# A change to a kernel

A Trainium2 kernel in raw Bass. Each change is traced through the code before it is run; then its result is given, and at the end why.

## The inputs

The reference program's inputs, by name, type and shape:

~~~text
x: float32 [2, 512, 128]
ctx_1024: float32 [2, 77, 128]
mask_Bx1xSxS2_if1: int32 [2, 1, 512, 77]
g_xattn: float32 [4]
g_ffn: float32 [4]
L0_xattn_Wq: float32 [128, 128]
L0_xattn_bq: float32 [128]
L0_xattn_Wo: float32 [128, 128]
L0_xattn_bo: float32 [128]
L0_ffn_w1: float32 [128, 512]
L0_ffn_b1: float32 [512]
L0_ffn_w2: float32 [512, 128]
L0_ffn_b2: float32 [128]
L1_xattn_Wq: float32 [128, 128]
L1_xattn_bq: float32 [128]
L1_xattn_Wk: float32 [128, 8]
L1_xattn_bk: float32 [8]
L1_xattn_Wv: float32 [128, 8]
L1_xattn_bv: float32 [8]
L1_xattn_Wo: float32 [128, 128]
L1_xattn_bo: float32 [128]
L1_ffn_gate_w: float32 [16, 128]
L1_ffn_w_gate_up: float32 [16, 128, 128]
L1_ffn_w_down: float32 [16, 64, 128]
L1_ffn_shared_w_gate: float32 [352, 128]
L1_ffn_shared_w_up: float32 [352, 128]
L1_ffn_shared_w_down: float32 [128, 352]
L1_ffn_shared_gate_w: float32 [1, 128]
L2_xattn_wq: float32 [128, 128]
L2_xattn_bq: float32 [128]
L2_xattn_wk: float32 [128, 128]
L2_xattn_bk: float32 [128]
L2_xattn_wv: float32 [128, 128]
L2_xattn_bv: float32 [128]
L2_xattn_wo: float32 [128, 128]
L2_xattn_bo: float32 [128]
L2_ffn_router_w: float32 [32, 128]
L2_ffn_router_b: float32 [32]
L2_ffn_weights1: float32 [32, 128, 32]
L2_ffn_bias1: float32 [32, 32]
L2_ffn_weights2: float32 [32, 32, 128]
L2_ffn_bias2: float32 [32, 128]
L3_xattn_Wq: float32 [128, 128]
L3_xattn_Wk: float32 [128, 128]
L3_xattn_Wv: float32 [128, 128]
L3_xattn_gru_wi: float32 [384, 128]
L3_xattn_gru_wh: float32 [384, 128]
L3_xattn_gru_bi: float32 [384]
L3_xattn_gru_bh: float32 [384]
L3_xattn_slot_norm_w: float32 [128]
L3_xattn_input_norm_w: float32 [128]
L3_ffn_rhs: float32 [128, 128]
~~~

## The kernel

This version passes the check below. Parts that the changes do not touch are left out, as marked.

~~~python
from contextlib import ExitStack
import numpy as np
import concourse.bass as bass
from concourse import mybir
ALU = mybir.AluOpType
ACT = mybir.ActivationFunctionType
AX = mybir.AxisListType
F32 = mybir.dt.float32
F32R = mybir.dt.float32r
BF16 = mybir.dt.bfloat16
I32 = mybir.dt.int32
P = 128
B = 2
S = 512
D = 128
T = S // P
# ... lines 17 to 39 left out
ROUND = 1.5 * 2.0 ** 23
# ... lines 41 to 59 left out
    at, out = 0, {}
# ... lines 61 to 83 left out
SHARED = len(SHC)
# ... lines 85 to 88 left out
        self.key, self.us, self.after = key, us, after
        self.engine, self.phase, self.half, self.args = key[0], key[1], key[2], key[3:]
        self.later, self.left, self.end = 0.0, us, None
def all_steps():
    steps = {}
    def chain(b):
        def step(phase, *args, after=(), then=None, **takes):
            previous = list(after)
            for engine, us in takes.items():
                key = engine, phase, b, *args
                steps[key] = Step(key, us, previous + (then or {}).get(engine, []))
                previous = [key]
# ... lines 101 to 107 left out
def prepare_steps(step):
    at = of(PREPARATION)
    step("keys_in", 0, pe=0.3, act=0.3, dve=1.66, pool=1.7)
    step("mask_parts", dve=0.9)
    step("masks", after=[at("dve", "mask_parts")], pe=0.87, act=0.96)
    for layer in range(3):
        before = [at("dve", "values_in", layer - 1)] if layer else [at("dve", "keys_in", 0)]
        step("values_in", layer, then={"dve": before}, pe=1.4, dve=1.25)
    for layer in (1, 2):
        step("keys_in", layer, after=[at("pe", "keys_in", layer - 1)], then={"dve": [at("dve", "keys_in", layer - 1)]},
             pe=0.3, act=0.33, dve=1.22, pool=1.7)
    step("out_bias", act=0.1)
    step("out_bias", pe=0.67)
    step("out_bias", after=[at("act", "out_bias"), at("pe", "out_bias")], dve=1.7)
    step("slots_in", 0, act=2.0, dve=2.6)
    step("slots_in", 1, after=[at("dve", "slots_in", 0)], pe=0.25, act=0.3)
    step("slots_in", 2, after=[at("act", "slots_in", 1)], pe=0.55, act=0.55)
    step("slots_in", 2, dve=1.13)
    step("slots_in", 3, after=[at("act", "slots_in", 2)], pe=2.8, act=1.0)
    step("slots_in", 3, after=[at("pe", "slots_in", 3)], dve=0.3)
    step("slots_in", 4, after=[at("dve", "slots_in", 2)], pe=0.55, act=0.45)
    step("slots_in", 4, after=[at("pe", "slots_in", 4)], dve=0.2)
def half_steps(b, step):
    at, prepared = of(b), of(PREPARATION)
    def in_order(engine, phase, *args):
        return [at(engine, phase, *args[:-1], args[-1] - 1)] if args[-1] else []
    def norm(stage, after=()):
        for h in range(2):
            step("norm", stage, h, after=list(after) + in_order("dve", "norm", stage, h),
                 then={"pool": in_order("pool", "norm", stage, h)}, dve=0.62, pool=0.9)
        if stage < 7:
# ... lines 139 to 147 stand in the diff
        step(phase, c, after=after + in_order("pe", phase, c), pe=0.9 if c else 1.12,
             **({"act": 0.5} if (phase, c) == ("down2", chunks - 1) else {}))
    def attention(stage, layer):
        bias(stage)
        turn(stage)
        step("query", layer, after=[at("act", "turn", stage)], then={"act": [prepared("act", "keys_in", 0)]},
             pe=0.86, act=0.58, dve=0.65)
        for t in range(T):
            ready = [at("act", "query", layer), prepared("dve", "keys_in", layer)]
            if not layer:
                ready.append(prepared("dve", "mask_parts"))
            step("maxima", layer, t, after=ready + in_order("pe", "maxima", layer, t),
                 then={"dve": in_order("dve", "maxima", layer, t)}, pe=0.25 if layer else 0.88, dve=1.53)
        step("max_rows", layer, after=[at("dve", "maxima", layer, T - 1)], pe=0.45, act=0.5)
        for j in range(NJ):
            ready = [at("act", "max_rows", layer), at("dve", "query", layer), prepared("pool", "keys_in", layer)]
            if not layer:
                ready.append(prepared("act", "masks"))
            step("scores", layer, j, after=ready + in_order("pe", "scores", layer, j), pe=0.95 if layer else 1.95, act=1.95)
        for j in range(NJ):
            evicted = {"act": 0.5} if j == NJ - 1 else {}
            for phase, made in (("sums", 0), ("values", layer)):
                step(phase, layer, j, after=[at("act", "scores", layer, j), prepared("dve", "values_in", made)]
                     + in_order("pe", phase, layer, j), pe=0.86, **evicted)
        step("sum_rows", layer, after=[at("act", "sums", layer, NJ - 1)], pe=0.44, dve=0.92)
        step("spread", layer, after=[at("dve", "sum_rows", layer)], then={"dve": [at("act", "values", layer, NJ - 1)]},
             pe=0.44, dve=0.6)
        step("project", stage, layer, after=[at("dve", "spread", layer)], then={"dve": [at("pool", "bias", stage)]},
             pe=0.88, dve=0.65)
        norm(stage + 1, [at("dve", "project", stage, layer)])
    norm(0)
    attention(0, 0)
    bias(1)
    turn(1)
    for m in range(C0):
        step("hidden0", m, after=[at("act", "turn", 1)] + in_order("pe", "hidden0", m), pe=0.86,
             **{"act" if m % 2 else "dve": 0.62})
        down("down0", m, C0, [at("act" if m % 2 else "dve", "hidden0", m)])
    step("back", 1, after=[at("pe", "down0", C0 - 1), at("pool", "bias", 1)], dve=0.65)
    norm(2, [at("dve", "back", 1)])
    attention(2, 1)
    turn(3)
    step("gates1", after=[at("act", "turn", 3)], pe=0.92, dve=3.0, act=0.2)
    step("weights_turn", after=[at("act", "gates1")], dve=1.97, pe=0.43, act=0.5)
    for k in range(PIECES):
        step("gate", k, after=[at("act", "turn", 3)] + in_order("pe", "gate", k),
             then={"act": in_order("act", "gate", k) + ([at("dve", "up", k - 2)] if k > 1 else [])}, pe=0.86, act=0.5)
        step("up", k, after=[at("act", "turn", 3)] + in_order("pe", "up", k),
             then={"dve": in_order("dve", "up", k) + [at("act", "gate", k)]}, pe=0.86, dve=0.6)
# ... lines 197 to 199 left out
    for c in range(C1):
        step("weigh", c, after=[at("act", "weights_turn"), prepared("act", "slots_in", 0)] + in_order("pe", "weigh", c),
             then={"dve": [at("dve", "up", SHARED + c)]}, pe=0.22, dve=0.6)
        down("down1", c, C1, [at("dve", "weigh", c)])
    step("back", 3, after=[at("pe", "down1", C1 - 1)], dve=0.65)
    norm(4, [at("dve", "back_shared"), at("dve", "back", 3)])
    attention(4, 2)
    turn(5)
    step("router", after=[at("act", "turn", 5)], pe=0.92, dve=1.74)
    step("choice_turn", after=[at("dve", "router")], pe=0.43, act=0.5, dve=0.33)
    for c in range(C2):
        step("hidden2", c, after=[at("act", "turn", 5)] + in_order("pe", "hidden2", c), pe=0.86)
# ... lines 212 to 216 left out
    norm(6, [at("dve", "back", 5)])
    step("slot_rows", after=[at("pe", "down2", C2)], pool=0.4)
    for it in range(ITERS):
        new = [at("dve", "gru_end", it - 1) if it else at("dve", "norm_end", 6, 1)]
        step("square", it, after=new, act=1.1, pool=1.2)
        step("slots_turn", it, after=new, pe=0.44, act=0.5)
        step("slot_products", it, after=[at("act", "slots_turn", it), prepared("dve", "slots_in", 3)],
             then={"dve": [at("pool", "square", it)]}, pe=0.92, dve=0.39)
        step("slot_scores", it, after=[at("dve", "slot_products", it)], then={"act": [at("pool", "slot_rows")]},
             pe=0.44, dve=0.6, act=0.6)
        for i in range(3):
            reader = "act" if i < 2 else "dve"
            step("hidden", it, i, after=[at("act", "slots_turn", it), prepared("act", "slots_in", 4)]
                 + in_order("pe", "hidden", it, i), then={"act": in_order("act", "hidden", it, i)}, pe=0.89,
                 **{reader: 0.54 if i < 2 else 0.6})
        step("slot_inverse", it, after=[at("act", "slot_scores", it), prepared("act", "slots_in", 3)], dve=0.5)
        for t in range(T):
            step("gru", it, t, after=[at("dve", "slot_inverse", it)] + in_order("pe", "gru", it, t),
# ... lines 235 to 242 stand in the diff
    step("quantised", after=[at("dve", "turn", 7), prepared("dve", "slots_in", 4)], pe=0.25, dve=1.83)
def schedule():
    steps = all_steps()
    for b, tenths in LATER.items():
# ... lines 247 to 256 left out
    banks = BankTurn()
    drained, fillers, tiled = {}, {}, "whole"
# ... lines 259 to 276 left out
        _, at, st = best
# ... lines 278 to 313 left out
        bank = self.deal([("idle", None)], drained)[0][0][1]
# ... lines 315 to 317 left out
        for name, bank in dealt:
# ... lines 319 to 323 left out
def units_of(phase, b, args):
    if phase == "keys_in":
        return [(("k", *args), "act")]
    if phase == "values_in":
        return [(("v", *args, j), "dve") for j in range(NJ)]
    if phase == "masks":
        return [(("mask_t", i), "act") for i in range(B)]
    if phase == "slots_in":
        return [[], [(("pn_t",), "act")], [(("kproj",), "act"), (("vproj",), "act")],
# ... lines 333 to 339 stand in the diff
        return [(("p", args[0], b, args[1], g), "act") for g in range(LANES)]
    if phase in OF_CHUNKS:
        return [((OF_CHUNKS[phase], args[0], b), "act")] if args[1] == 0 else []
    if phase == "hidden0":
# ... lines 344 to 354 left out
    if phase == "gru":
        return [(("u", args[0], b, args[1]), "dve")]
    one = {"query": ("q", "dve"), "max_rows": ("max_t", "act"), "sum_rows": ("sum_t", "dve"), "spread": ("inv", "dve"),
           "out_bias": ("obias", "dve"), "gates1": ("gates1", "dve"), "weights_turn": ("comb_t", "act"),
# ... lines 359 to 378 left out
class Banks:
    def __init__(self, psum, filled, drained):
        self.psum, self.filled, self.drained = psum, filled, drained
        self.bank_of, self.before, self.filled_at, self.drained_at = {}, {}, {}, {}
        for phase, b, args in ORDERS["pe"]:
# ... lines 384 to 395 left out
    def bank(self, *name):
        return self.psum[:, self.bank_of[name], :]
    def full(self, *name):
        return self.filled, self.filled_at[name]
    def emptied(self, *name):
        return self.drained_at[name]
# ... lines 402 to 405 left out
def program(nc, a, out):
    with ExitStack() as ctx:
        def sb(name, shape, dt=F32):
            return ctx.enter_context(nc.sbuf_tensor(name, shape, dt))
# ... lines 410 to 444 left out
        def half(name):
            lo, hi = halves_at[name]
            return halves[:, lo:hi]
        ident = const("ident")
# ... lines 449 to 454 stand in the diff
        mask_t = sb("mask_t", [CTX, B, S], BF16)
        gain = sb("gain", [P, 8])
        gbias = sb("gbias", [P, 4, D])
        k_t = sb("k_t", [P, 3, B, CTX])
# ... lines 459 to 483 left out
        mv = sb("mv", [P, B, T, 2])
        nw = sb("nw", [P, B, 3, T])
        xn = sb("xn", [P, B, T, D])
        xn_t = sb("xn_t", [P, B, S])
# ... lines 488 to 495 left out
        wide = sb("wide", [P, B, max(C1 + len(SHC), LANES * NJ), S])
# ... lines 497 to 505 left out
        slots = xn
        pv_t, sum_t = q_u, xn_t
        lhs_q = nothot_t
# ... lines 509 to 516 left out
        tr, tz, nn, kept = by_tile(wide[:, :, 7, :]), by_tile(wide[:, :, 8, :]), by_tile(xn_t), by_tile(q_u)
# ... lines 518 to 525 left out
        drained = {"act": sem("bank_drained_by_act"), "dve": sem("bank_drained_by_dve")}
# ... lines 527 to 529 left out
        dve_step = sem("dve_step")
        pool_step = sem("pool_step")
        act_step = sem("act_step")
# ... lines 533 to 543 left out
        def per_half(name):
            return [sem(f"{name}_{b}") for b in range(B)]
        var_ready = per_half("var_ready")
        xn_rstd_ready = per_half("xn_rstd_ready")
        xn_ready = per_half("xn_ready")
        q_hi_ready = per_half("q_hi_ready")
        rinv_ready = per_half("rinv_ready")
        bias_added = per_half("bias_added")
        gap_ready = per_half("gap_ready")
        second_ready = per_half("second_ready")
        comb_ready = per_half("comb_ready")
        hot_ready = per_half("hot_ready")
        nothot_ready = per_half("nothot_ready")
        sq_ready = per_half("sq_ready")
        rstd_ready = per_half("rstd_ready")
        nmax_ready = per_half("nmax_ready")
        vw_ready = per_half("vw_ready")
        slot_rows_ready = per_half("slot_rows_ready")
# ... lines 562 to 567 stand in the diff
        stored = sem("stored")
        banks = Banks(psum, filled, drained)
        BIASED = {0: 0, 1: 1, 2: 2, 4: 3}
        GAIN_OF = [0, 4, 1, 5, 2, 6, 3, 7]
        block = ctx.enter_context(nc.Block())
        @block.sync
        def _(sp):
# ... lines 575 to 604 left out
            for b in range(B):
                sp.wait_ge(*banks.full("out", 1, b))
# ... lines 607 to 617 left out
        def _(pool):
            G = nc.gpsimd
            steps = [0]
            def link(ins):
                steps[0] += 1
                ins.then_inc(pool_step, 1)
                pool.wait_ge(pool_step, steps[0])
            def norm(b, stage, h):
                tiles = slice(2 * h, 2 * h + 2)
                pool.wait_ge(var_ready[b], 2 * stage + h + 1)
                link(G.tensor_scalar(nw[:, b, 0, tiles], mv[:, b, tiles, 1], LN_EPS, None, ALU.add))
                G.tensor_tensor(nw[:, b, 2, tiles], nw[:, b, 0, tiles], minus_half[:, tiles], ALU.pow)\
                 .then_inc(xn_rstd_ready[b], 1)
            def bias(b, stage):
                if stage == 0:
                    pool.wait_ge(*banks.emptied("obias", PREPARATION))
                pool.wait_ge(xn_ready[b], T * (stage + 1))
                G.tensor_tensor(x[:, b, :, :], x[:, b, :, :],
                                gbias[:, BIASED[stage]:BIASED[stage] + 1, :].broadcast_to([P, T, D]),
                                ALU.add).then_inc(bias_added[b], 1)
            def keys_in(b, layer):
                pool.wait_ge(k_parts, layer + 1)
                spread_keys(G, layer, k_lo, keys_lo, keys_lo_ready)
            def slot_rows(b):
                pool.wait_ge(*banks.full("y", 5, b))
                G.memset(ex[:, b, :], RMS_EPS).then_inc(slot_rows_ready[b], 1)
            def square(b, it):
                pool.wait_ge(sq_ready[b], it + 1)
# ... lines 646 to 652 stand in the diff
            G.memset(minus_half[:, :], -0.5)
            G.memset(keys_hi[:, :, :, GK:GKP].bitcast(F32), 0.0)
            G.memset(keys_lo[:, :, :, GK:GKP].bitcast(F32), 0.0)
            G.memset(minus_max[:, GK:GKP].bitcast(F32), 0.0)
            G.memset(vproj[:, :, CTX:KEYS], 0.0)
            G.memset(ctx_4[:, :, GK:GKP], 0.0)
            G.memset(mx[:, :, :, :], 0.0).then_inc(consts_made, 1)
# ... lines 660 to 666 stand in the diff
        def _(pe):
            def start_unit(*name):
                if banks.reused(*name):
                    pe.wait_ge(*banks.free(*name))
                return banks.bank(*name)
# ... lines 672 to 679 left out
            def keys_in(b, layer):
# ... lines 681 to 685 left out
            def values_in(b, layer):
# ... lines 687 to 695 left out
            def out_bias(b):
# ... lines 697 to 703 left out
            def masks(b):
# ... lines 705 to 710 left out
            def slots_in(b, i):
# ... lines 712 to 744 left out
            def turn(b, stage):
# ... lines 746 to 748 left out
                for t in range(T):
                    pe.wait_ge(xn_ready[b], T * stage + t + 1)
                    last = nc.tensor.transpose(bk[:, t * P:(t + 1) * P], (y if stage == 7 else xn)[:, b, t, :], ident)
                last.then_inc(filled, 1)
            def query(b, layer):
                bk = start_unit("q", layer, b)
                pe.wait_ge(*banks.emptied("xn_t", 2 * layer, b))
                mm(bk, w(f"attn{layer}", "wq")[:, 0:D], xn_t[:, b, :]).then_inc(filled, 1)
# ... lines 757 to 849 left out
            def hidden0(b, m):
                bk = start_unit("h0", b, m)
                if m == 0:
                    pe.wait_ge(loaded["ffn0"], 16)
                    pe.wait_ge(*banks.emptied("xn_t", 1, b))
                mm(bk, w("ffn0", "w1")[:, m * P:(m + 1) * P], xn_t[:, b, :]).then_inc(filled, 1)
            def down0(b, m):
                add_chunk(partial(m, "out", 1, b), w("ffn0", "w2"), m, P, "h0", m, b, m == C0 - 1)
            def gates1(b):
                bk = start_unit("gates1", b)
                pe.wait_ge(loaded["ffn1"], 16)
                pe.wait_ge(*banks.emptied("xn_t", 3, b))
# ... lines 862 to 865 left out
            def first_product(name, shared_weights, weights, b, k):
                bk = start_unit(name, b, k)
                if k == 0:
                    pe.wait_ge(loaded["ffn1"], 16)
                    pe.wait_ge(*banks.emptied("xn_t", 3, b))
# ... lines 871 to 894 left out
            def router(b):
                bk = start_unit("router", b)
                pe.wait_ge(loaded["ffn2"], 16)
                pe.wait_ge(*banks.emptied("xn_t", 5, b))
# ... lines 899 to 907 left out
            def hidden2(b, c):
                bk = start_unit("h2", b, c)
                if c == 0:
                    pe.wait_ge(loaded["ffn2"], 16)
                    pe.wait_ge(*banks.emptied("xn_t", 5, b))
                mm(bk, w("ffn2", "w1")[:, c * P:(c + 1) * P], xn_t[:, b, :], stop=False)
# ... lines 914 to 923 left out
            def slots_turn(b, it):
                bk = start_unit("slots_t", it, b)
                for t in range(T):
                    if it == 0:
                        pe.wait_ge(xn_ready[b], T * 6 + t + 1)
                    elif t == 0:
                        pe.wait_ge(slots_ready[b], it)
                    last = nc.tensor.transpose(bk[:, t * P:(t + 1) * P], slots[:, b, t, :], ident)
# ... lines 932 to 954 left out
            def gru(b, it, t):
                bk = start_unit("u", it, b, t)
                if t == 0:
                    if it == 0:
                        pe.wait_ge(slot_rows_ready[b], 1)
                    pe.wait_ge(vw_ready[b], it + 1)
                mm(bk[:, 0:UPDATE], ex[0:KEYS, b, t * P:(t + 1) * P], vw_s[0:KEYS, b, :]).then_inc(filled, 1)
# ... lines 962 to 968 stand in the diff
            mine = {"keys_in": keys_in, "values_in": values_in, "out_bias": out_bias, "masks": masks, "slots_in": slots_in,
                    "turn": turn, "query": query, "maxima": maxima, "max_rows": max_rows, "scores": scores, "sums": sums, "values": values,
                    "sum_rows": sum_rows, "spread": spread, "project": project, "hidden0": hidden0, "down0": down0,
                    "gates1": gates1, "gate": gate, "up": up, "weights_turn": weights_turn,
                    "weigh": weigh, "down_shared": down_shared, "down1": down1, "router": router, "choice_turn": choice_turn, "hidden2": hidden2, "choose": choose,
                    "down2": down2, "slots_turn": slots_turn, "hidden": hidden, "slot_products": slot_products,
                    "slot_scores": slot_scores, "gru": gru, "quantised": quantised}
# ... lines 976 to 978 left out
            for phase, b, args in ORDERS["pe"]:
                if ("pe", phase, b, *args) in IDLE_FILLERS:
                    keep_warm(*IDLE_FILLERS["pe", phase, b, *args])
                mine[phase](b, *args)
        @block.scalar
        def _(act):
            A = nc.scalar
            steps = [0]
            def link(ins):
                steps[0] += 1
                ins.then_inc(act_step, 1)
                act.wait_ge(act_step, steps[0])
            def empty(dst, fn, name, rows_=P, cols_=512, **kw):
                act.wait_ge(*banks.full(*name))
                A.activation(dst, banks.bank(*name)[0:rows_, 0:cols_], fn, **kw).then_inc(drained["act"], 1)
            def keys_out(layer):
                act.wait_ge(*banks.full("k", layer))
                A.activation(k_t[:, layer, :, :].rearrange("p b k -> p (b k)"), banks.bank("k", layer)[:, 0:B * CTX],
                             ACT.Identity, bias=col(f"bk{layer}")).then_inc(drained["act"], 1)
            def round_(name, dst):
                lo, hi = rounded_at[name]
                A.activation(dst[:, :], rounded_in[:, lo:hi], ACT.Copy).then_inc(rounded_ready, 1)
            def keys_in(b, layer):
# ... lines 1002 to 1004 left out
            def masks(b):
                for i in range(B):
                    empty(mask_t[:, i, :], ACT.Copy, ("mask_t", i), CTX)
            def out_bias(b):
                act.wait_ge(loaded["rows"], 16)
                A.activation(gain[:, :], row("g"), ACT.Tanh).then_inc(gain_ready, 1)
            def slots_in(b, i):
                if i == 0:
                    act.wait_ge(loaded["rounded"], 16)
                    round_("sel1", sel1)
                    for i in range(2):
                        last = A.activation(gate_bias[:, i:i + 1], col("bi", i), ACT.Identity, bias=col("bh", i))
                    last.then_inc(gate_bias_ready, 1)
                    act.wait_ge(loaded["ctx_rows"], 16)
                    for i in range(B):
                        last = A.activation(pn[:, i, :], ctx_rows[:, i, :], ACT.Square, accum_out=p_ss[:, i:i + 1])
                    last.then_inc(p_ss_ready, 1)
                elif i == 1:
                    empty(pn_t[:, :], ACT.Copy, ("pn_t",), cols_=B * CTX, scale=col("w_in"))
                elif i == 2:
                    empty(kproj[:, :], ACT.Copy, ("kproj",), cols_=B * CTX)
                    act.wait_ge(consts_made, 1)
                    act.wait_ge(*banks.full("vproj"))
                    A.activation(vproj[:, :, 0:CTX], banks.bank("vproj")[:, 0:B * CTX].rearrange("p (b k) -> p b k", b=B),
                                 ACT.Copy).then_inc(drained["act"], 1)
                elif i == 3:
                    for i in range(B):
                        empty(vw[0:KEYS, i, 0:3 * D], ACT.Copy, ("vw", i), KEYS, 3 * D)
                else:
                    empty(rscale_b[:, :], ACT.Copy, ("rscale",), cols_=D)
                    empty(hidden_bias[:, :], ACT.Copy, ("hb",), cols_=D, scale=0.5)
# ... lines 1036 to 1041 stand in the diff
                 .then_inc(q_hi_ready[b], 1)
            def max_rows(b, layer):
                empty(mx_t[:, b, :], ACT.Copy, ("max_t", layer, b))
            def scores(b, layer, j):
                for g in range(LANES):
                    empty(wide[:, b, LANES * j + g, :], ACT.Exp, ("p", layer, b, j, g), scale=DH ** -0.5)
            def sums(b, layer, j):
                if j == NJ - 1:
                    empty(sum_t[:, b, :], ACT.Copy, ("sum", layer, b))
            def values(b, layer, j):
                empty(pv_t[:, b, :], ACT.Copy, ("pv", layer, b))
            def hidden0(b, m):
                if m % 2:
                    empty(wide[:, b, m, :], ACT.Relu, ("h0", b, m), bias=col("b1", m))
            def gates1(b):
                act.wait_ge(gap_ready[b], 1)
                A.activation(route_s[:, b, 4, :], route_s[:, b, 3, :], ACT.Exp)
                A.activation(route_s[:, b, 7, :], lg[:, b, :, E1], ACT.Tanh, scale=0.5).then_inc(second_ready[b], 1)
            def gate(b, k):
# ... lines 1061 to 1063 left out
                empty(act_s[k % 2][0:r, b, :], ACT.Silu, ("gate", b, k), r)
            def weights_turn(b):
                act.wait_ge(zeros_made, 1)
                empty(comb_t[0:2 * E1, b, :], ACT.Copy, ("comb_t", b), 2 * E1)
            def choice_turn(b):
                empty(hot_t[:, b, :], ACT.Copy, ("hot_t", b), E2)
            def choose(b, c):
                if c % 2:
                    empty(wide[:, b, c, :], ACT.Relu, ("h2", b, c), bias=col("bias1", c))
            def down2(b, c):
                empty(expert_out[:, b, :], ACT.Relu, ("y", 5, b))
            def square(b, it):
                if it == 0:
                    act.wait_ge(*banks.full("y", 5, b))
                    act.wait_ge(xn_ready[b], T * 7)
                else:
                    act.wait_ge(slots_ready[b], it)
                for t in range(T):
                    last = A.activation(sq[:, b, t, :], slots[:, b, t, :], ACT.Square, accum_out=nw[:, b, 1, t:t + 1])
                last.then_inc(sq_ready[b], 1)
            def slots_turn(b, it):
                empty(slots_t[:, b, :], ACT.Copy, ("slots_t", it, b))
            def slot_scores(b, it):
# ... lines 1087 to 1089 left out
                A.activation(ex[0:CTX, b, :], banks.bank("s", it, b)[0:CTX, :], ACT.Exp, bias=nmax[0:CTX, b, 0:1],
                             accum_out=nmax[0:CTX, b, 1:2]).then_inc(drained["act"], 1)
            def hidden(b, it, i):
                act.wait_ge(*banks.full("hidden", it, b, i))
                A.activation(gates_h[:, b, :, i * D:(i + 1) * D],
                             banks.bank("hidden", it, b, i).rearrange("p (t d) -> p t d", t=T), ACT.Copy)\
                 .then_inc(drained["act"], 1)
            def gru_r(b, it):
                act.wait_ge(*banks.emptied("u", it, b, T - 1))
                A.activation(tr[:, b, :, :], gates[:, b, :, 0:D], ACT.Tanh, scale=0.5).then_inc(r_ready[b], 1)
            def gru_z(b, it):
                link(A.activation(tz[:, b, :, :], gates[:, b, :, D:2 * D], ACT.Tanh, scale=0.5))
                A.activation(tz[:, b, :, :], tz[:, b, :, :], ACT.Identity, bias=half_col[:, :], scale=0.5)\
                 .then_inc(z_ready[b], 1)
# ... lines 1104 to 1110 stand in the diff
                    "hidden": hidden, "gru_r": gru_r, "gru_z": gru_z, "gru_end": gru_end}
            for phase, b, args in ORDERS["act"]:
                mine[phase](b, *args)
        @block.vector
        def _(dve):
            V = nc.vector
            steps = [0]
            def link(ins):
                steps[0] += 1
                ins.then_inc(dve_step, 1)
                dve.wait_ge(dve_step, steps[0])
            def norm(b, stage, h):
# ... lines 1123 to 1125 left out
                for t in tiles:
                    last = V.bn_stats(stats[:, b, t, :], x[:, b, t, :])
                link(last)
                for t in tiles:
                    last = V.bn_aggr(mv[:, b, t, :], stats[:, b, t, :])
# ... lines 1131 to 1153 stand in the diff
                return tile.rearrange("p t d -> p (t d)")
            def add_out(b, stage):
                dve.wait_ge(*banks.full("out", stage, b))
                if stage in BIASED:
                    dve.wait_ge(bias_added[b], BIASED[stage] + 1)
                g = GAIN_OF[stage]
                V.scalar_tensor_tensor(flat(x[:, b, :, :]), banks.bank("out", stage, b), gain[:, g:g + 1],
                                       flat(x[:, b, :, :]), ALU.mult, ALU.add).then_inc(drained["dve"], 1)
                dve.wait_ge(*banks.emptied("out", stage, b))
            def keys_in(b, layer):
# ... lines 1164 to 1169 left out
                V.tensor_tensor(k_lo[:, layer, :, :], k_t[:, layer, :, :], k_hi[:, layer, :, :].bitcast(F32),
                                ALU.subtract).then_inc(k_parts, 1)
# ... lines 1172 to 1176 left out
            def mask_parts(b):
# ... lines 1178 to 1182 left out
            def out_bias(b):
# ... lines 1184 to 1189 left out
                dve.wait_ge(*banks.full("obias", PREPARATION))
                for i, stage in enumerate((0, 2, 4)):
                    g, at_ = GAIN_OF[stage], BIASED[stage]
                    last = V.scalar_tensor_tensor(gbias[:, at_, :], banks.bank("obias", PREPARATION)[:, i * D:(i + 1) * D],
                                                  gain[:, g:g + 1], gbias[:, at_, :], ALU.mult, ALU.add)
                last.then_inc(drained["dve"], 1)
            def values_in(b, layer):
# ... lines 1197 to 1201 left out
                for j in range(NJ):
                    dve.wait_ge(*banks.full("v", layer, j))
# ... lines 1204 to 1209 left out
            def slots_in(b, i):
# ... lines 1211 to 1223 left out
                elif i == 2:
# ... lines 1225 to 1229 left out
                    V.tensor_scalar(rq[:, :], rq[:, :], ROUND, 127.0, ALU.subtract, ALU.min).then_inc(rq_ready, 1)
                elif i == 3:
                    dve.wait_ge(*banks.full("kq"))
                    V.tensor_scalar(kq[:, :], banks.bank("kq")[:, 0:B * CTX], col("w_slot"), D ** -0.5, ALU.mult,
                                    ALU.mult).then_inc(drained["dve"], 1)
                elif i == 4:
                    dve.wait_ge(*banks.full("rq_t"))
                    V.tensor_scalar(rhs_q[:, :], banks.bank("rq_t")[:, 0:D], -127.0, None, ALU.max)\
                     .then_inc(drained["dve"], 1)
            def query(b, layer):
                dve.wait_ge(q_hi_ready[b], layer + 1)
                V.scalar_tensor_tensor(q_lo[:, b, :], banks.bank("q", layer, b), col(f"bq{layer}"),
                                       q_hi[:, b, :].bitcast(F32), ALU.add, ALU.subtract).then_inc(drained["dve"], 1)
            def maxima(b, layer, t):
                if layer == 0 and t == 0:
                    dve.wait_ge(consts_made, 1)
                for g in range(LANES):
                    dve.wait_ge(*banks.full("max", layer, b, t, g))
# ... lines 1248 to 1250 left out
            def sum_rows(b, layer):
                dve.wait_ge(*banks.full("sum_t", layer, b))
# ... lines 1253 to 1258 left out
            def spread(b, layer):
                dve.wait_ge(*banks.emptied("pv", layer, b))
                dve.wait_ge(*banks.full("inv", layer, b))
# ... lines 1262 to 1265 left out
            def hidden0(b, m):
                if m % 2 == 0:
                    dve.wait_ge(*banks.full("h0", b, m))
# ... lines 1269 to 1278 left out
            def gates1(b):
                rev = const("rev16").unsqueeze(1).broadcast_to([P, T, E1])
                dve.wait_ge(*banks.full("gates1", b))
# ... lines 1282 to 1291 left out
                V.tensor_tensor(gap, second, top, ALU.subtract).then_inc(gap_ready[b], 1)
# ... lines 1293 to 1307 left out
            def up(b, k):
                r, at_ = (SHC[k][1], C1 + k) if k < SHARED else (P, k - SHARED)
                dve.wait_ge(*banks.emptied("gate", b, k))
                dve.wait_ge(*banks.full("up", b, k))
                V.tensor_tensor(wide[0:r, b, at_, :], act_s[k % 2][0:r, b, :], banks.bank("up", b, k)[0:r, :], ALU.mult)\
                 .then_inc(drained["dve"], 1)
            def weigh(b, c):
                dve.wait_ge(*banks.emptied("up", b, SHARED + c))
                dve.wait_ge(*banks.full("e_w", b, c))
# ... lines 1317 to 1326 left out
            def back_shared(b):
                dve.wait_ge(*banks.full("s_out", b))
# ... lines 1329 to 1333 left out
            def router(b):
                rev = const("rev32").unsqueeze(1).broadcast_to([P, T, E2])
                dve.wait_ge(*banks.full("router", b))
                V.tensor_tensor(lg[:, b, :, :], banks.bank("router", b)[:, 0:T * E2].rearrange("p (t e) -> p t e", t=T),
                                row("router_b").unsqueeze(1).broadcast_to([P, T, E2]), ALU.add)\
# ... lines 1339 to 1342 left out
            def choice_turn(b):
                dve.wait_ge(zeros_made, 1)
                dve.wait_ge(*banks.emptied("hot_t", b))
                V.tensor_scalar(nothot_t[0:E2, b, :], hot_t[:, b, :], 1.0, -MASKED, ALU.subtract, ALU.mult)\
                 .then_inc(nothot_ready[b], 1)
            def choose(b, c):
                if c % 2 == 0:
                    dve.wait_ge(*banks.full("h2", b, c))
                    V.tensor_scalar(wide[:, b, c, :], banks.bank("h2", b, c), col("bias1", c), 0.0, ALU.add, ALU.max)\
                     .then_inc(drained["dve"], 1)
            def slot_products(b, it):
                dve.wait_ge(*banks.full("st", it, b))
                dve.wait_ge(rstd_ready[b], it + 1)
                V.tensor_tensor(products[:, b, :, :],
                                banks.bank("st", it, b)[:, 0:T * CTX].rearrange("p (t k) -> p t k", t=T),
                                nw[:, b, 2, :].unsqueeze(2).broadcast_to([P, T, CTX]), ALU.mult).then_inc(drained["dve"], 1)
            def slot_scores(b, it):
                dve.wait_ge(*banks.full("s", it, b))
                V.tensor_reduce(nmax[0:CTX, b, 0:1], banks.bank("s", it, b)[0:CTX, :], AX.X, ALU.max, negate=True)\
                 .then_inc(nmax_ready[b], 1)
            def hidden(b, it, i):
                if it == 0:
                    dve.wait_ge(*banks.emptied("hb"))
                dve.wait_ge(*banks.full("hidden", it, b, i))
                V.scalar_tensor_tensor(gates_h[:, b, :, 2 * D:3 * D],
                                       banks.bank("hidden", it, b, i).rearrange("p (t d) -> p t d", t=T), 0.5,
                                       hidden_bias[:, :].unsqueeze(1).broadcast_to([P, T, D]), ALU.mult, ALU.add)\
                 .then_inc(drained["dve"], 1)
            def slot_inverse(b, it):
# ... lines 1372 to 1377 left out
            def gru(b, it, t):
                u = banks.bank("u", it, b, t)
                inverse = route_s[:, b, 1, t:t + 1]
# ... lines 1381 to 1383 left out
                dve.wait_ge(*banks.full("u", it, b, t))
                link(V.reciprocal(inverse, u[:, 3 * D:3 * D + 1]))
                V.scalar_tensor_tensor(gates[:, b, t, :], u[:, 0:3 * D], inverse, gates_h[:, b, t, :], ALU.mult, ALU.add)\
                 .then_inc(drained["dve"], 1)
            def gru_r(b, it):
                dve.wait_ge(r_ready[b], it + 1)
# ... lines 1390 to 1401 stand in the diff
                dve.wait_ge(slots_ready[b], ITERS)
                g = GAIN_OF[6]
# ... lines 1404 to 1413 stand in the diff
                dve.wait_ge(*banks.full("out", 7, b))
                for t in range(T):
                    last = V.scalar_tensor_tensor(xn[:, b, t, :], banks.bank("out", 7, b)[:, t * P:(t + 1) * P],
                                                  route_s[:, b, 3, t:t + 1], rscale_b[:, :], ALU.mult, ALU.mult)
                last.then_inc(drained["dve"], 1)
# ... lines 1419 to 1431 stand in the diff
            for phase, b, args in ORDERS["dve"]:
                mine[phase](b, *args)
def _constants():
    part = np.arange(P)
# ... lines 1436 to 1457 left out
def _side_by_side(m, n=P):
    k = -(-m.shape[0] // n)
    full = np.zeros((k * n,) + m.shape[1:], m.dtype)
    full[:m.shape[0]] = m
    return full.reshape(k, n, -1).transpose(1, 0, 2).reshape(n, -1)
def _layout(i):
# ... lines 1464 to 1466 left out
    def grouped(m, rest=0.0):
        m = filled(m, GROUPS * VALUES).reshape(m.shape[:-1] + (GROUPS, VALUES))
        m = np.concatenate([m, np.full(m.shape[:-1] + (2 * G3,), rest, m.dtype)], -1)
# ... lines 1470 to 1511 left out
~~~

## The check

Each version is built for the chip and then run in the instruction-level simulator with its race detector on. The run must end, and the outputs must be finite and agree with the reference within bounds. A version can fail by a data race, a semaphore race, a deadlock, NaN or inf, wrong values, a read of memory that it has not written, or a refusal by the build. The simulator fills memory that was never written with NaN and refuses most reads of bytes that still belong to an earlier tile.

## Change 1, to the kernel above

~~~diff
--- before.py
+++ after.py
@@ -139,9 +139,13 @@
             for h in range(2):
                 step("norm_end", stage, h, after=[at("pool", "norm", stage, h)] + in_order("dve", "norm_end", stage, h), dve=0.51)
         else:
-            step("norm_end", stage, 1, after=[at("pool", "norm", stage, 1)], dve=3.87)
+            step("norm_end", stage, 1, after=[at("pool", "norm", stage, 1)], dve=0.1)
+            step("scaled", after=[at("dve", "norm_end", stage, 1)], act=1.0, dve=2.1)
     def turn(stage):
-        step("turn", stage, after=[at("dve", "norm_end", stage, 1)], pe=0.44, **{"act" if stage < 7 else "dve": 0.55})
+        if stage < 7:
+            step("turn", stage, after=[at("dve", "norm_end", stage, 1)], pe=0.44, act=0.55)
+        else:
+            step("turn", stage, after=[at("dve", "scaled")], pe=0.44, act=0.55, dve=0.25)
     def bias(stage):
         step("bias", stage, after=[at("dve", "norm_end", stage, 1), prepared("dve", "out_bias")], pool=1.2)
     def down(phase, c, chunks, after):
@@ -235,8 +239,8 @@
                  then={"dve": [at("act", "hidden", it, 1), at("dve", "hidden", it, 2)] + in_order("dve", "gru", it, t)},
                  pe=0.65, dve=0.69)
         step("gru_r", it, after=[at("dve", "gru", it, T - 1)], act=0.53, dve=1.3)
-        step("gru_z", it, after=[at("dve", "gru", it, T - 1)], act=1.23, dve=0.6)
-        step("gru_end", it, after=[at("dve", "gru_r", it)], then={"dve": [at("dve", "gru_z", it)]}, act=0.53, dve=1.3)
+        step("gru_z", it, after=[at("dve", "gru", it, T - 1)], act=1.23, pool=1.27)
+        step("gru_end", it, after=[at("dve", "gru_r", it)], then={"dve": [at("pool", "gru_z", it)]}, act=0.53, dve=1.3)
     step("slots_back", after=[at("dve", "gru_end", ITERS - 1)], dve=0.65)
     norm(7, [at("dve", "slots_back")])
     turn(7)
@@ -333,7 +337,7 @@
                 [(("kq",), "dve"), (("vw", 0), "act"), (("vw", 1), "act")],
                 [(("rq_t",), "dve"), (("rscale",), "act"), (("hb",), "act")]][args[0]]
     if phase == "turn":
-        return [(("xn_t", args[0], b), "dve" if args[0] == 7 else "act")]
+        return [(("xn_t", args[0], b), "act")]
     if phase == "maxima":
         return [(("max", args[0], b, args[1], g), "dve") for g in range(LANES)]
     if phase == "scores":
@@ -449,6 +453,7 @@
         ident16, sel2 = half("ident16"), half("sel2")
         key_of = half("key_of")[0:CTX, :]
         half_col = sb("half_col", [P, 1])
+        round_col = sb("round_col", [P, 1])
         zeros16 = sb("zeros16", [P, P], BF16)
         sel1 = sb("sel1", [P, C1 * P], F32R)
         mask_b16 = sb("mask_b16", [P, B, T, CTX], BF16)
@@ -562,6 +567,10 @@
         r_ready = per_half("r_ready")
         n_in_ready = per_half("n_in_ready")
         z_ready = per_half("z_ready")
+        kept_ready = per_half("kept_ready")
+        centre_ready = per_half("centre_ready")
+        scaled_ready = per_half("scaled_ready")
+        lhs_ready = per_half("lhs_ready")
         n_ready = per_half("n_ready")
         slots_ready = per_half("slots_ready")
         x_final = per_half("x_final")
@@ -646,7 +655,11 @@
                 link(G.tensor_scalar(nw[:, b, 0, :], nw[:, b, 1, :], 1.0 / D, RMS_EPS, ALU.mult, ALU.add))
                 G.tensor_tensor(nw[:, b, 2, :], nw[:, b, 0, :], minus_half[:, :], ALU.pow)\
                  .then_inc(rstd_ready[b], 1)
+            def gru_z(b, it):
+                pool.wait_ge(z_ready[b], it + 1)
+                G.tensor_tensor(kept[:, b, :, :], tz[:, b, :, :], slots[:, b, :, :], ALU.mult).then_inc(kept_ready[b], 1)
             G.memset(half_col[:, :], 0.5)
+            G.memset(round_col[:, :], -ROUND)
             G.memset(zeros16[:, :], 0.0)
             G.memset(nmax[:, :, 2:3], 1.0)
             G.memset(vw[:, :, 3 * D:UPDATE], 1.0)
@@ -660,7 +673,7 @@
             G.memset(comb_t[:, :, :].bitcast(F32), 0.0)
             G.memset(nothot_t[:, :, :], 0.0).then_inc(zeros_made, 1)
             pool.wait_ge(consts_made, 1)
-            mine = {"norm": norm, "bias": bias, "keys_in": keys_in, "square": square, "slot_rows": slot_rows}
+            mine = {"norm": norm, "bias": bias, "keys_in": keys_in, "square": square, "slot_rows": slot_rows, "gru_z": gru_z}
             for phase, b, args in ORDERS["pool"]:
                 mine[phase](b, *args)
         @block.tensor
@@ -962,7 +975,7 @@
             def quantised(b):
                 bk = start_unit("out", 7, b)
                 pe.wait_ge(*banks.emptied("rq_t"))
-                pe.wait_ge(*banks.emptied("xn_t", 7, b))
+                pe.wait_ge(lhs_ready[b], 1)
                 for t in range(T):
                     last = mm(bk[:, t * P:(t + 1) * P], lhs_q[:, b, t * P:(t + 1) * P], rhs_q[:, :])
                 last.then_inc(filled, 1)
@@ -1036,6 +1049,14 @@
             def turn(b, stage):
                 if stage < 7:
                     empty(xn_t[:, b, :], ACT.Copy, ("xn_t", stage, b))
+                else:
+                    empty(lhs_q[:, b, :], ACT.Identity, ("xn_t", 7, b), bias=round_col[:, :])
+            def scaled(b):
+                act.wait_ge(centre_ready[b], 1)
+                for t in range(T):
+                    last = A.activation(xn[:, b, t, :], x[:, b, t, :], ACT.Identity, bias=nw[:, b, 0, t:t + 1],
+                                        scale=nw[:, b, 2, t:t + 1])
+                last.then_inc(scaled_ready[b], 1)
             def query(b, layer):
                 act.wait_ge(*banks.full("q", layer, b))
                 A.activation(q_hi[:, b, :], banks.bank("q", layer, b), ACT.Identity, bias=col(f"bq{layer}"))\
@@ -1104,7 +1125,7 @@
             def gru_end(b, it):
                 act.wait_ge(n_in_ready[b], it + 1)
                 A.activation(nn[:, b, :, :], tr[:, b, :, :], ACT.Tanh).then_inc(n_ready[b], 1)
-            mine = {"keys_in": keys_in, "masks": masks, "out_bias": out_bias, "slots_in": slots_in, "turn": turn,
+            mine = {"keys_in": keys_in, "masks": masks, "out_bias": out_bias, "slots_in": slots_in, "turn": turn, "scaled": scaled,
                     "query": query, "max_rows": max_rows, "scores": scores, "sums": sums, "values": values,
                     "hidden0": hidden0, "gates1": gates1, "gate": gate, "weights_turn": weights_turn, "choice_turn": choice_turn,
                     "choose": choose, "down2": down2, "square": square, "slots_turn": slots_turn, "slot_scores": slot_scores,
@@ -1131,23 +1152,22 @@
                 last.then_inc(var_ready[b], 1)
             def norm_end(b, stage, h):
                 dve.wait_ge(xn_rstd_ready[b], 2 * stage + h + 1)
-                for t in range(2 * h, 2 * h + 2) if stage < 7 else range(T):
-                    last = V.tensor_scalar(xn[:, b, t, :], x[:, b, t, :], mv[:, b, t, 0:1], nw[:, b, 2, t:t + 1],
-                                           ALU.subtract, ALU.mult)
-                    if stage < 7:
-                        last.then_inc(xn_ready[b], 1)
-                if stage < 7:
+                if stage == 7:
+                    V.scalar_tensor_tensor(nw[:, b, 0, :], mv[:, b, :, 0], -1.0, nw[:, b, 2, :], ALU.mult, ALU.mult)\
+                     .then_inc(centre_ready[b], 1)
                     return
-                link(last)
+                for t in range(2 * h, 2 * h + 2):
+                    V.tensor_scalar(xn[:, b, t, :], x[:, b, t, :], mv[:, b, t, 0:1], nw[:, b, 2, t:t + 1],
+                                    ALU.subtract, ALU.mult).then_inc(xn_ready[b], 1)
+            def scaled(b):
+                dve.wait_ge(scaled_ready[b], 1)
                 amax, scale, inverse = (route_s[:, b, i, :] for i in (2, 3, 4))
                 link(V.tensor_reduce(amax, xn[:, b, :, :], AX.X, ALU.max, apply_absolute_value=True))
                 link(V.tensor_scalar(scale, amax, 1e-12, 1.0 / 127.0, ALU.max, ALU.mult))
                 link(V.reciprocal(inverse, scale))
                 for t in range(T):
-                    last = V.tensor_scalar(y[:, b, t, :], xn[:, b, t, :], inverse[:, t:t + 1], ROUND, ALU.mult, ALU.add)
-                link(last)
-                V.tensor_scalar(y[:, b, :, :], y[:, b, :, :], ROUND, 127.0, ALU.subtract, ALU.min)\
-                 .then_inc(xn_ready[b], T)
+                    V.tensor_scalar(y[:, b, t, :], xn[:, b, t, :], inverse[:, t:t + 1], ROUND, ALU.mult, ALU.add)\
+                     .then_inc(xn_ready[b], 1)
             def lane_heads(g):
                 return slice(g * LANE, (g + 1) * LANE, DH)
             def flat(tile):
@@ -1390,12 +1410,10 @@
                 link(V.tensor_tensor(tr[:, b, :, :], tr[:, b, :, :], gates_h[:, b, :, 2 * D:3 * D], ALU.mult))
                 V.tensor_tensor(tr[:, b, :, :], tr[:, b, :, :], gates[:, b, :, 2 * D:3 * D], ALU.add)\
                  .then_inc(n_in_ready[b], 1)
-            def gru_z(b, it):
-                dve.wait_ge(z_ready[b], it + 1)
-                V.tensor_tensor(kept[:, b, :, :], tz[:, b, :, :], slots[:, b, :, :], ALU.mult)
             def gru_end(b, it):
                 dve.wait_ge(n_ready[b], it + 1)
                 link(V.scalar_tensor_tensor(nn[:, b, :, :], tz[:, b, :, :], 1.0, nn[:, b, :, :], ALU.subtract, ALU.mult))
+                dve.wait_ge(kept_ready[b], it + 1)
                 V.tensor_tensor(slots[:, b, :, :], kept[:, b, :, :], nn[:, b, :, :], ALU.subtract)\
                  .then_inc(slots_ready[b], 1)
             def slots_back(b):
@@ -1404,10 +1422,8 @@
                 link(V.scalar_tensor_tensor(flat(x[:, b, :, :]), flat(slots[:, b, :, :]), gain[:, g:g + 1],
                                             flat(x[:, b, :, :]), ALU.mult, ALU.add))
             def turn(b, stage):
-                if stage == 7:
-                    dve.wait_ge(*banks.full("xn_t", 7, b))
-                    V.tensor_scalar(lhs_q[:, b, :], banks.bank("xn_t", 7, b), -127.0, None, ALU.max)\
-                     .then_inc(drained["dve"], 1)
+                dve.wait_ge(*banks.emptied("xn_t", 7, b))
+                V.tensor_scalar(lhs_q[:, b, :], lhs_q[:, b, :], -127.0, 127.0, ALU.max, ALU.min).then_inc(lhs_ready[b], 1)
             def quantised(b):
                 g = GAIN_OF[7]
                 dve.wait_ge(*banks.emptied("rscale"))
@@ -1419,13 +1435,13 @@
                 dve.wait_ge(*banks.emptied("out", 7, b))
                 V.scalar_tensor_tensor(flat(x[:, b, :, :]), flat(xn[:, b, :, :]), gain[:, g:g + 1],
                                        flat(x[:, b, :, :]), ALU.mult, ALU.add).then_inc(x_final[b], 1)
-            mine = {"norm": norm, "norm_end": norm_end, "keys_in": keys_in, "mask_parts": mask_parts, "values_in": values_in,
+            mine = {"norm": norm, "norm_end": norm_end, "scaled": scaled, "keys_in": keys_in, "mask_parts": mask_parts, "values_in": values_in,
                     "out_bias": out_bias, "slots_in": slots_in, "query": query, "maxima": maxima, "sum_rows": sum_rows, "spread": spread,
                     "project": project,
                     "hidden0": hidden0, "back": back, "gates1": gates1, "weights_turn": weights_turn,
                     "back_shared": back_shared, "up": up, "weigh": weigh, "router": router, "choice_turn": choice_turn,
                     "choose": choose, "slot_products": slot_products, "slot_scores": slot_scores, "hidden": hidden,
-                    "slot_inverse": slot_inverse, "gru": gru, "gru_r": gru_r, "gru_z": gru_z, "gru_end": gru_end,
+                    "slot_inverse": slot_inverse, "gru": gru, "gru_r": gru_r, "gru_end": gru_end,
                     "slots_back": slots_back,
                     "turn": turn, "quantised": quantised}
             V.memset(idle_t, 0.0).then_inc(idle_made, 1)
~~~

### Trace

1. Hunks in order.
 - Step table: `norm_end` 7 shrinks to 0.1 and a `scaled` step (act, dve) follows. `turn` 7 becomes pe, act, dve. The second part of `gru_z` moves from dve to pool. `units_of("turn")` names act as the drainer of the `xn_t` bank for stage 7 too.
 - Buffers and semaphores: `round_col` [128,1] and four per-half semaphores, `kept_ready`, `centre_ready`, `scaled_ready`, `lhs_ready`.
 - Pool: `gru_z` writes `kept`, and a memset writes `round_col`.
 - PE: `quantised` waits on `lhs_ready`.
 - ACT: `turn` 7 writes `lhs_q`; `scaled` writes `xn`.
 - DVE: `norm_end` 7 writes `nw[:, b, 0, :]`. `scaled` writes amax, scale, inverse and `y`. `gru_z` goes and `gru_end` gains a wait. `turn` 7 clamps `lhs_q` in place.

2. Step keys against handlers. `step("scaled", ..., act=1.0, dve=2.1)` makes keys without args, and both ACT and DVE define `scaled(b)` and list it in `mine`. Pool `gru_z(b, it)` is in pool's `mine`; it is removed from DVE's `mine` and from DVE's step. ACT keeps its own. DVE `turn(b, stage)` lost its `if stage == 7`. Could it be called for an earlier stage? The table gives dve to `turn` only in the else branch, so the only call is stage 7. `norm_end` 7 has the key with h=1 alone.

3. `norm_end` 7 input. DVE waits `xn_rstd_ready` >= 2*7+1+1 = 16. Pool increments once per (stage, h): stages 0 to 6 give 14, then 15 and 16. At 16 both halves of `nw[:, b, 2, :]` are made, and pool's reads of `nw[:, b, 0, tiles]` are done, since the incrementing `pow` is their last reader. So overwriting `nw[:, b, 0, :]` is ordered. The op is (mv * -1.0) * rstd with [128,4] operands, all SBUF and fp32. `mv` was made by DVE before `var_ready`, which pool awaited.

4. ACT `scaled`. It waits `centre_ready[b]` >= 1, then for t=0..3 writes `xn` = x*rstd - mean*rstd. The Trainium skill's ScalarE page gives scale*in + bias, with each allowed as a [128,1] pointer, so the operands are legal. `x` was written in `slots_back` under `link` before the statistics. `nw` 2 came from pool, reached through DVE's wait. Does anyone still read `xn`, which is `slots`? DVE read it in `slots_back` (linked). ACT squares and PE slot transposes fed the GRU that led here. Pool's last `gru_z` read precedes `kept_ready` 3-or-whichever last count, which DVE awaited before the final slots write. Nothing is left open.

5. DVE `scaled`. It waits `scaled_ready` 1, and ACT's fourth instruction carries that increment. Amax, scale and inverse are each linked. Then y[t] = xn*inverse + ROUND, one increment per t. `xn_ready` before it: T*7 = 28. Increments give 29, 30, 31, 32; PE `turn` 7 waits T*7+t+1 = 29, 30, 31, 32. Each transpose waits for exactly its own tile. The total stays at 32 as before. Only DVE increments it, in order, so no other increment can meet the wait.

6. Value path. `y` now holds 12582912 + n, between 2^23 and 2^24, so fp32 holds it exactly with n rounded to an integer. The PE transpose writes the input dtype uncast, per the PSUM page of the Trainium skill. ACT then computes Identity(in - ROUND), an exact fp32 subtraction giving n. |n| is at most about 127, which fits even bf16 exactly; the dtype of `lhs_q` stands in left-out lines. Then max -127 and min 127 on DVE. Formerly min ran before the transpose and max after; the composition is the same.

 The centring changes from (x-mean)*rstd to x*rstd-mean*rstd, an fp32 rounding difference, which could flip a rare rounding by one step. No gross value error follows.

7. `round_col`. Pool's memset comes before `G.memset(mx...).then_inc(consts_made, 1)`. ACT waits `consts_made` in `slots_in` 2, long before `turn` 7. `half_col`, beside it, is read by ACT on the same footing. Written before read.

8. `lhs_q` (= `nothot_t`). ACT writes it after `full("xn_t", 7, b)`, a PE increment later than PE's `choose` reads of `nothot_t` for that half. DVE waits `emptied("xn_t", 7, b)`, now counted on `drained["act"]` because `units_of` was changed and `empty` increments that semaphore. DVE clamps the identical range in place, then increments `lhs_ready` to 1; PE waits 1. The old dve drain increment was removed together with its table entry, so the counts agree. The inner code of `Banks` is partly left out.

9. Pool `gru_z`. `z_ready` >= it+1, with ACT incrementing once per it. `tz`, `slots` and `kept` are SBUF, so GpSimd may access them. Each core reads its own partitions written by ACT or DVE, not by another core. For it=0, earlier content of `q_u` (`pv_t`) was read long before, through the PE/DVE chain that leads to gates. For it=1, the previous reader of `kept` is DVE's subtract, which gives `slots_ready` 1; ACT `square` and PE `slots_turn` await that before gates for it=1 exist. Ordered.

10. `gru_end` on DVE. The first instruction reads `tz`, but the new wait on `kept_ready` stands after it, and DVE's wait on `z_ready` is gone. Is `tz` complete then? Only `n_ready` >= it+1 guards. That increment is on ACT's `gru_end`. If ACT's queue holds `gru_z` ahead of `gru_end`, ACT's strict FIFO, as the PSUM page states it, puts the Tanh after the Identity that makes `tz`. That page speaks of the queue; the code itself relies on ACT finishing in order, for `square` increments only on its last of four instructions.

 Could the schedule put ACT `gru_end` first? The table has no edge between them. ACT `gru_z` is ready with `gru_r`, after `gru` T-1, while `gru_end` is ready only after act 0.53 plus dve 1.3. `gru_z` also has the longer tail: 1.23 + 1.27 + 1.3 against 0.53 + 1.3. The inversion needs the other half to hold ACT throughout and the picker to favour the shorter chain. The picker's lines are left out, so this remains a possible data race, not a shown one.

11. Later overwrites. `gates` and `tz` for it+1: ACT and pool reads precede `kept_ready` or, for ACT's `gru_r`, `r_ready`, both awaited by DVE before `slots_ready` it+1, which gates the next round. `nn` is linked before the subtract reads it. DVE `quantised` overwrites `xn` and `x` after DVE has waited `scaled_ready`, so ACT's reads of `x` are over.

12. Deadlock. Each new or changed wait has its edge in the table: pool `gru_z` on act, dve `gru_end` on pool, act `scaled` on `norm_end`, dve `scaled` on act, pe `turn` on dve `scaled`, act `turn` on pe, dve `turn` on act, pe `quantised` on dve `turn`. Queue orders come from one schedule that respects those edges, so no cycle appears. Eight more semaphores and a [128,1] tile are small growth.

13. Weighing. No fault is certain. The riskiest access is DVE's read of `tz` in `gru_end`, closed by `n_ready` through ACT's queue order provided `gru_z` is queued first, as its readiness suggests. The forecast is a pass, with a data race on `tz` as the main alternative.

Verdict before the run: it passes the check (chance of passing: 80 in 100).

### Result

The version failed with a data race.

~~~text
RaceCondition: Single-core race (core 0)
WRITE(wide) without proper synchronization with prior op READ(wide) which is Activation instruction #187, but this WRITE is only synchronized with Activation instructions through #185.
Prior Instruction I-3119 : ACT Activation out=[dt.float32@wide_set+4096:[[12288, 128], [1, 512]]] in=[dt.float32@wide_set+4736:[[12288, 128], [384, 4], [1, 128]], 0, 0.5, 0] func=ActivationFunctionType.Tanh  update:S[act_step]++1
Current Instruction I-4147 : DVE TensorScalarPtr wait:S[dve_step]>=99 out=[dt.float32@wide_set+4608:[[12288, 128], [1, 384]]] in=[dt.float32@psum_set+1024:[[4096, 128], [1, 384]], dt.float32@route_s_set+4:[[64, 128], [1, 1]], dt.float32@wide_set:[[12288, 128], [1, 384]]] op0=AluOpType.mult reverse0=False op1=AluOpType.add reverse1=False apply_transpose=False is_tensor_scalar_addr=False is_scalar_tensor_tensor=True is_tensor_tensor_scan=False negate_second_output=False  update:S[bank_drained_by_dve]++1
~~~

## Trying a fix

The READ is I-3119, ACT #187: `gru_z`'s first Tanh, reading `gates` into `tz`. The WRITE is I-4147: DVE's `gru` result for t=0 of that half. DVE is synchronized with ACT only through #185. ACT's `gru_z` has no wait; it leaned on `gru_r`, whose `emptied("u", it, b, T - 1)` wait stood ahead in the queue. Both become ready together. Formerly the chains were 0.53+1.3+0.53+1.3=3.66 for `gru_r` and 1.23+0.6+1.3=3.13 for `gru_z`; `pool=1.27` makes the latter 3.80. The left-out picker therefore likely puts `gru_z` first, before `gates` is complete. `gru_z` needs its own wait; forcing the old order would leave the dependence hidden. DVE `gru_end` makes the same slip: it reads `tz` before awaiting `kept_ready`, so that wait moves up.

~~~diff
--- before.py
+++ after.py
@@ -1120,4 +1120,5 @@
                 A.activation(tr[:, b, :, :], gates[:, b, :, 0:D], ACT.Tanh, scale=0.5).then_inc(r_ready[b], 1)
             def gru_z(b, it):
+                act.wait_ge(*banks.emptied("u", it, b, T - 1))
                 link(A.activation(tz[:, b, :, :], gates[:, b, :, D:2 * D], ACT.Tanh, scale=0.5))
                 A.activation(tz[:, b, :, :], tz[:, b, :, :], ACT.Identity, bias=half_col[:, :], scale=0.5)\
@@ -1413,6 +1414,6 @@
             def gru_end(b, it):
                 dve.wait_ge(n_ready[b], it + 1)
+                dve.wait_ge(kept_ready[b], it + 1)
                 link(V.scalar_tensor_tensor(nn[:, b, :, :], tz[:, b, :, :], 1.0, nn[:, b, :, :], ALU.subtract, ALU.mult))
-                dve.wait_ge(kept_ready[b], it + 1)
                 V.tensor_tensor(slots[:, b, :, :], kept[:, b, :, :], nn[:, b, :, :], ALU.subtract)\
                  .then_inc(slots_ready[b], 1)
~~~

Either order of `gru_r` and `gru_z` now waits for all four `gates` tiles. Through `z_ready`, pool also inherits DVE's progress before it reads `slots` and overwrites `kept`; `kept_ready` then covers both inputs of `gru_end`. No semaphore count changes, and both waits follow existing step edges, so a deadlock is unlikely. The remaining risk is a fault in the later stage 7 rewrite, such as an alias in left-out lines or the rounding bounds. Chance of passing: 86 in 100.

The patched version passed the check.

The pass confirms that with both hunks the race is gone and no later fault shows; the patched version was not run on a chip. No run tested either hunk alone. The new wait in `gru_z` cures the fault. The moved one gives up the overlap of Pool's product with DVE's first `gru_end` instruction, where `z_ready` would do for `tz`. "covers both inputs of `gru_end`" leaves out `nn`, which `n_ready` covers. The message itself shows `gru_z` ahead of `gru_r`: behind it, the WRITE could only be the next round's, which comes after DVE's wait on `kept_ready` and so after #187. Only the picker's reason stays a guess, since its lines are left out.

## Why change 1 failed

Against another engine's work, a place in a queue passes on only the waits that stand before it. Before the change, `gru_z` was protected by standing behind `gru_r`; the table gives both the predecessor `gru` T-1 and no edge between them. A chip could be harmed, since the code lets `z` be computed from bytes of `gates` that this round has not yet written, and the Trainium skill's architecture overview calls unsynced access to the same memory a real hazard.

The trace in hindsight. Step 10 came close and compared the wrong pair. It noted that "`gru_z` is ready with `gru_r`", then weighed `gru_z` only against `gru_end`, although the printed `gru_z` body has no wait and its order behind `gru_r` was assumed.

Step 12 asked whether each new wait has an edge, not whether the edge from `gru` to ACT `gru_z` has a wait. Step 13 called DVE's read of `tz` the riskiest access and passed over ACT's read of `gates`. Step 9 leaned on it too, with its chain "that leads to gates": without a wait in `gru_z`, `z_ready` did not imply that `gates` was written. Its conclusion for `slots` and for the printed uses of `kept` holds by another way: the table's edges put ACT's `square` of the same round ahead of `gru_z`, and `square` waits for `xn_ready` or `slots_ready`.

Step 10's own suspicion, DVE's first `gru_end` instruction reading `tz` before the wait on `kept_ready`, is a separate fault, possible only if ACT's `gru_end` were queued before its `gru_z` (not run). The patched version does not have it: `kept_ready` is awaited before that read, and Pool gives it only after its own wait on `z_ready`.

To carry over. When a change alters costs or engines in a step table that decides queue order, check that what each handler's table edge from another engine names is awaited in that handler, is implied by its other waits, or is awaited by a step that the table's edges keep ahead of it on the same queue. A wait held only by a sibling step that no edge keeps ahead protects nothing once the two swap.
